# Third SAGE round: residual rows loaded one pair ahead into a two-pair ring laid over the hidden-layer buffer, with the sync queue's loads and stores reordered

A Trainium2 kernel in raw Bass, reviewed for correctness before it was run.

## The reference

~~~python
import numpy as np
import jax
import jax.numpy as jnp
def _softmax(x, axis=-1):
    return jax.nn.softmax(x, axis=axis)
def _gelu(x):
    return jax.nn.gelu(x, approximate=True)
def _silu(x):
    return jax.nn.silu(x)
def _sigmoid(x):
    return jax.nn.sigmoid(x)
def _layernorm(x, axis=-1, eps=1e-05):
    m = jnp.mean(x, axis=axis, keepdims=True)
    v = jnp.var(x, axis=axis, keepdims=True)
    return (x - m) / jnp.sqrt(v + eps)
def _scatter_add(tgt, idx, src, axis=0):
    return tgt.at[idx].add(src)
def _segment_sum(src, seg, n):
    return jax.ops.segment_sum(src, seg, n)
kernel_name = 'mk_gnn_resnorm_d4_gnn_r32_1283e8'
def setup_inputs(seed: int=0):
    np.random.seed(seed)
    _w = jnp.asarray
    def _rec_inputs():
        import jax
        import jax.numpy as jnp
        _gk = jax.random.key(seed)
        x = -0.0003713 + 1 * jax.random.normal(jax.random.fold_in(_gk, 1), (50000, 128), jnp.float32)
        src = jax.random.randint(jax.random.fold_in(_gk, 2), (25000,), 0, 50000, jnp.int32)
        dst = jnp.minimum((50000 * jax.random.uniform(jax.random.fold_in(_gk, 3), (25000,)) ** 2.0).astype(jnp.int32), 49999)
        _o = jnp.argsort(dst, stable=True)
        src = src[_o]
        dst = dst[_o]
        edge_attr_16 = 0.000254156 + 0.999948 * jax.random.normal(jax.random.fold_in(_gk, 12), (25000, 16), jnp.float32)
        edge_type_8 = jax.random.randint(jax.random.fold_in(_gk, 14), (25000,), 0, 8, jnp.int32)
        edge_weight = jax.random.uniform(jax.random.fold_in(_gk, 15), (25000,), jnp.float32, 0.0, 0.999998)
        edge_weight1 = jax.random.uniform(jax.random.fold_in(_gk, 16), (25000, 1), jnp.float32, 0.0, 0.999999)
        return (x, src, dst, edge_attr_16, edge_type_8, edge_weight, edge_weight1)
    x, src, dst, edge_attr_16, edge_type_8, edge_weight, edge_weight1 = _rec_inputs()
    def _L0_gnn_setup():
        import jax, jax.numpy as jnp
        import numpy as np
        N_NODES = 3125
        N_EDGES = 50000
        D = 128
        def _sage_conv(x, src, dst, Wl, bl, Wr, n_nodes):
            msg = x[src]
            summed = jax.ops.segment_sum(msg, dst, num_segments=n_nodes)
            cnt = jax.ops.segment_sum(jnp.ones((src.shape[0],), x.dtype), dst, num_segments=n_nodes)
            mean = summed / jnp.maximum(cnt, 1.0)[:, None]
            return mean @ Wl + bl + x @ Wr
        key = jax.random.key(seed)
        ks = jax.random.split(key, 12)
        scale = 1.0 / np.sqrt(D)
        inp = {'x': jax.random.normal(ks[0], (N_NODES, D), jnp.float32), 'edge_index': jax.random.randint(ks[1], (2, N_EDGES), 0, N_NODES, dtype=jnp.int64)}
        for i in range(3):
            inp[f'Wl{i}'] = jax.random.normal(ks[2 + 3 * i], (D, D), jnp.float32) * scale
            inp[f'bl{i}'] = jnp.zeros((D,), jnp.float32)
            inp[f'Wr{i}'] = jax.random.normal(ks[3 + 3 * i], (D, D), jnp.float32) * scale
        return inp
    _L0_gnn_all = _L0_gnn_setup()
    _L0_gnn_in = {k: v for k, v in _L0_gnn_all.items() if k in ('Wl0', 'bl0', 'Wr0', 'Wl1', 'bl1', 'Wr1', 'Wl2', 'bl2', 'Wr2')}
    del _L0_gnn_all
    def _L1_gnn_setup():
        import jax, jax.numpy as jnp
        import numpy as np
        N, E, D_EDGE, D, D_HID = (50000, 25000, 16, 128, 256)
        key = jax.random.key(seed)
        ks = jax.random.split(key, 8)
        x = jax.random.normal(ks[0], (N, D), dtype=jnp.float32)
        edge_index = jax.random.randint(ks[1], (2, E), 0, N, dtype=jnp.int64)
        edge_attr = jax.random.normal(ks[2], (E, D_EDGE), dtype=jnp.float32)
        edge_weight = jax.random.uniform(ks[3], (E, 1), dtype=jnp.float32)
        bond_W = jax.random.normal(ks[4], (D_EDGE, D), dtype=jnp.float32) * (1.0 / np.sqrt(D_EDGE))
        bond_b = jnp.zeros((D,), dtype=jnp.float32)
        eps = jnp.zeros((1,), dtype=jnp.float32)
        W1 = jax.random.normal(ks[5], (D, D_HID), dtype=jnp.float32) * (1.0 / np.sqrt(D))
        b1 = jnp.zeros((D_HID,), dtype=jnp.float32)
        W2 = jax.random.normal(ks[6], (D_HID, D), dtype=jnp.float32) * (1.0 / np.sqrt(D_HID))
        b2 = jnp.zeros((D,), dtype=jnp.float32)
        return {'x': x, 'edge_index': edge_index, 'edge_attr': edge_attr, 'edge_weight': edge_weight, 'bond_W': bond_W, 'bond_b': bond_b, 'eps': eps, 'W1': W1, 'b1': b1, 'W2': W2, 'b2': b2}
    _L1_gnn_all = _L1_gnn_setup()
    _L1_gnn_in = {k: v for k, v in _L1_gnn_all.items() if k in ('bond_W', 'bond_b', 'eps', 'W1', 'b1', 'W2', 'b2')}
    del _L1_gnn_all
    def _L2_gnn_setup():
        import jax, jax.numpy as jnp
        import numpy as np
        N, C, E, T = (3125, 128, 18750, 128)
        EPS = 1e-05
        def gcn_conv(x, edge_index, edge_weight, W, b, improved_fill=2.0):
            n = x.shape[0]
            xw = x @ W
            loop = jnp.arange(n)
            row = jnp.concatenate([edge_index[0], loop])
            col = jnp.concatenate([edge_index[1], loop])
            ew = jnp.concatenate([edge_weight, jnp.full((n,), improved_fill, edge_weight.dtype)])
            deg = jax.ops.segment_sum(ew, col, num_segments=n)
            dinv = jnp.where(deg > 0, deg ** (-0.5), 0.0)
            norm = dinv[row] * ew * dinv[col]
            msg = xw[row] * norm[:, None]
            agg = jax.ops.segment_sum(msg, col, num_segments=n)
            return agg + b
        def layer_norm(x, g, b):
            mu = jnp.mean(x, axis=-1, keepdims=True)
            var = jnp.mean((x - mu) ** 2, axis=-1, keepdims=True)
            return (x - mu) * jax.lax.rsqrt(var + EPS) * g + b
        key = jax.random.key(seed)
        ks = jax.random.split(key, 16)
        s = 1.0 / np.sqrt(C)
        return {'x': jax.random.normal(ks[0], (N, C), jnp.float32), 'edge_index': jax.random.randint(ks[1], (2, E), 0, N, jnp.int64), 'edge_weight': jax.random.uniform(ks[2], (E,), jnp.float32), 't': jax.random.normal(ks[3], (T,), jnp.float32), 'W1': jax.random.normal(ks[4], (C, C), jnp.float32) * s, 'b1': jnp.zeros((C,), jnp.float32), 'g1': jnp.ones((C,), jnp.float32), 'be1': jnp.zeros((C,), jnp.float32), 'W2': jax.random.normal(ks[5], (C, C), jnp.float32) * s, 'b2': jnp.zeros((C,), jnp.float32), 'g2': jnp.ones((C,), jnp.float32), 'be2': jnp.zeros((C,), jnp.float32), 'Wt': jax.random.normal(ks[6], (T, C), jnp.float32) * (1.0 / np.sqrt(T)), 'bt': jnp.zeros((C,), jnp.float32)}
    _L2_gnn_all = _L2_gnn_setup()
    _L2_gnn_in = {k: v for k, v in _L2_gnn_all.items() if k in ('t', 'W1', 'b1', 'g1', 'be1', 'W2', 'b2', 'g2', 'be2', 'Wt', 'bt')}
    del _L2_gnn_all
    def _L3_gnn_setup():
        import jax, jax.numpy as jnp
        import numpy as np
        N = 3125
        E = 50000
        R = 8
        D = 128
        def _rel_conv(h, W, loop_w, b, src, dst, etype, relu):
            h_rel = jnp.einsum('ni,rio->rno', h, W)
            msg = h_rel[etype, src]
            agg = jax.ops.segment_sum(msg, dst, num_segments=h.shape[0])
            out = agg + h @ loop_w + b
            return jax.nn.relu(out) if relu else out
        key = jax.random.key(seed)
        ks = jax.random.split(key, 10)
        feats = jax.random.normal(ks[0], (N, D), dtype=jnp.float32)
        src = jax.random.randint(ks[1], (E,), 0, N, dtype=jnp.int32)
        dst = jax.random.randint(ks[2], (E,), 0, N, dtype=jnp.int32)
        etype = jax.random.randint(ks[3], (E,), 0, R, dtype=jnp.int32)
        s = 0.05
        W1 = jax.random.normal(ks[4], (R, D, D), dtype=jnp.float32) * s
        loop_w1 = jax.random.normal(ks[5], (D, D), dtype=jnp.float32) * s
        b1 = jnp.zeros((D,), dtype=jnp.float32)
        W2 = jax.random.normal(ks[6], (R, D, D), dtype=jnp.float32) * s
        loop_w2 = jax.random.normal(ks[7], (D, D), dtype=jnp.float32) * s
        b2 = jnp.zeros((D,), dtype=jnp.float32)
        return {'feats': feats, 'W1': W1, 'loop_w1': loop_w1, 'b1': b1, 'W2': W2, 'loop_w2': loop_w2, 'b2': b2, 'src': src, 'dst': dst, 'etype': etype}
    _L3_gnn_all = _L3_gnn_setup()
    _L3_gnn_in = {k: v for k, v in _L3_gnn_all.items() if k in ('W1', 'loop_w1', 'b1', 'W2', 'loop_w2', 'b2')}
    del _L3_gnn_all
    return {'x': x, 'src': src, 'dst': dst, 'edge_attr_16': edge_attr_16, 'edge_type_8': edge_type_8, 'edge_weight': edge_weight, 'edge_weight1': edge_weight1, 'L0_gnn_Wl0': _L0_gnn_in['Wl0'], 'L0_gnn_bl0': _L0_gnn_in['bl0'], 'L0_gnn_Wr0': _L0_gnn_in['Wr0'], 'L0_gnn_Wl1': _L0_gnn_in['Wl1'], 'L0_gnn_bl1': _L0_gnn_in['bl1'], 'L0_gnn_Wr1': _L0_gnn_in['Wr1'], 'L0_gnn_Wl2': _L0_gnn_in['Wl2'], 'L0_gnn_bl2': _L0_gnn_in['bl2'], 'L0_gnn_Wr2': _L0_gnn_in['Wr2'], 'L1_gnn_bond_W': _L1_gnn_in['bond_W'], 'L1_gnn_bond_b': _L1_gnn_in['bond_b'], 'L1_gnn_eps': _L1_gnn_in['eps'], 'L1_gnn_W1': _L1_gnn_in['W1'], 'L1_gnn_b1': _L1_gnn_in['b1'], 'L1_gnn_W2': _L1_gnn_in['W2'], 'L1_gnn_b2': _L1_gnn_in['b2'], 'L2_gnn_t': _L2_gnn_in['t'], 'L2_gnn_W1': _L2_gnn_in['W1'], 'L2_gnn_b1': _L2_gnn_in['b1'], 'L2_gnn_g1': _L2_gnn_in['g1'], 'L2_gnn_be1': _L2_gnn_in['be1'], 'L2_gnn_W2': _L2_gnn_in['W2'], 'L2_gnn_b2': _L2_gnn_in['b2'], 'L2_gnn_g2': _L2_gnn_in['g2'], 'L2_gnn_be2': _L2_gnn_in['be2'], 'L2_gnn_Wt': _L2_gnn_in['Wt'], 'L2_gnn_bt': _L2_gnn_in['bt'], 'L3_gnn_W1': _L3_gnn_in['W1'], 'L3_gnn_loop_w1': _L3_gnn_in['loop_w1'], 'L3_gnn_b1': _L3_gnn_in['b1'], 'L3_gnn_W2': _L3_gnn_in['W2'], 'L3_gnn_loop_w2': _L3_gnn_in['loop_w2'], 'L3_gnn_b2': _L3_gnn_in['b2']}
def reference(x, src, dst, edge_attr_16, edge_type_8, edge_weight, edge_weight1, L0_gnn_Wl0, L0_gnn_bl0, L0_gnn_Wr0, L0_gnn_Wl1, L0_gnn_bl1, L0_gnn_Wr1, L0_gnn_Wl2, L0_gnn_bl2, L0_gnn_Wr2, L1_gnn_bond_W, L1_gnn_bond_b, L1_gnn_eps, L1_gnn_W1, L1_gnn_b1, L1_gnn_W2, L1_gnn_b2, L2_gnn_t, L2_gnn_W1, L2_gnn_b1, L2_gnn_g1, L2_gnn_be1, L2_gnn_W2, L2_gnn_b2, L2_gnn_g2, L2_gnn_be2, L2_gnn_Wt, L2_gnn_bt, L3_gnn_W1, L3_gnn_loop_w1, L3_gnn_b1, L3_gnn_W2, L3_gnn_loop_w2, L3_gnn_b2):
    import jax
    import jax.numpy as jnp
    def _L0_gnn_ref(x, edge_index, Wl0, bl0, Wr0, Wl1, bl1, Wr1, Wl2, bl2, Wr2):
        import jax, jax.numpy as jnp
        import numpy as np
        N_NODES = 3125
        N_EDGES = 50000
        D = 128
        def _sage_conv(x, src, dst, Wl, bl, Wr, n_nodes):
            msg = x[src]
            summed = jax.ops.segment_sum(msg, dst, num_segments=n_nodes)
            cnt = jax.ops.segment_sum(jnp.ones((src.shape[0],), x.dtype), dst, num_segments=n_nodes)
            mean = summed / jnp.maximum(cnt, 1.0)[:, None]
            return mean @ Wl + bl + x @ Wr
        src, dst = (edge_index[0], edge_index[1])
        n = x.shape[0]
        layers = [(Wl0, bl0, Wr0), (Wl1, bl1, Wr1), (Wl2, bl2, Wr2)]
        h = x
        for Wl, bl, Wr in layers[:-1]:
            h = _sage_conv(h, src, dst, Wl, bl, Wr, n)
            h = jax.nn.relu(h)
        Wl, bl, Wr = layers[-1]
        return _sage_conv(h, src, dst, Wl, bl, Wr, n)
    def _L1_gnn_ref(x, edge_index, edge_attr, edge_weight, bond_W, bond_b, eps, W1, b1, W2, b2):
        import jax, jax.numpy as jnp
        import numpy as np
        N, E, D_EDGE, D, D_HID = (50000, 25000, 16, 128, 256)
        edge_emb = edge_attr @ bond_W + bond_b
        src = edge_index[0]
        dst = edge_index[1]
        message = jax.nn.gelu(x[src] + edge_emb, approximate=False) * edge_weight
        agg = jax.ops.segment_sum(message, dst, num_segments=x.shape[0])
        h = (1.0 + eps) * x + agg
        h = jax.nn.relu(h @ W1 + b1)
        return h @ W2 + b2
    def _L2_gnn_ref(x, edge_index, edge_weight, t, W1, b1, g1, be1, W2, b2, g2, be2, Wt, bt):
        import jax, jax.numpy as jnp
        import numpy as np
        N, C, E, T = (3125, 128, 18750, 128)
        EPS = 1e-05
        def gcn_conv(x, edge_index, edge_weight, W, b, improved_fill=2.0):
            n = x.shape[0]
            xw = x @ W
            loop = jnp.arange(n)
            row = jnp.concatenate([edge_index[0], loop])
            col = jnp.concatenate([edge_index[1], loop])
            ew = jnp.concatenate([edge_weight, jnp.full((n,), improved_fill, edge_weight.dtype)])
            deg = jax.ops.segment_sum(ew, col, num_segments=n)
            dinv = jnp.where(deg > 0, deg ** (-0.5), 0.0)
            norm = dinv[row] * ew * dinv[col]
            msg = xw[row] * norm[:, None]
            agg = jax.ops.segment_sum(msg, col, num_segments=n)
            return agg + b
        def layer_norm(x, g, b):
            mu = jnp.mean(x, axis=-1, keepdims=True)
            var = jnp.mean((x - mu) ** 2, axis=-1, keepdims=True)
            return (x - mu) * jax.lax.rsqrt(var + EPS) * g + b
        h = gcn_conv(x, edge_index, edge_weight, W1, b1)
        h = layer_norm(jax.nn.relu(h), g1, be1)
        h = h + jax.nn.relu(t @ Wt + bt)
        h = gcn_conv(h, edge_index, edge_weight, W2, b2)
        h = layer_norm(jax.nn.relu(h), g2, be2)
        return h
    def _L3_gnn_ref(feats, W1, loop_w1, b1, W2, loop_w2, b2, src, dst, etype):
        import jax, jax.numpy as jnp
        import numpy as np
        N = 3125
        E = 50000
        R = 8
        D = 128
        def _rel_conv(h, W, loop_w, b, src, dst, etype, relu):
            h_rel = jnp.einsum('ni,rio->rno', h, W)
            msg = h_rel[etype, src]
            agg = jax.ops.segment_sum(msg, dst, num_segments=h.shape[0])
            out = agg + h @ loop_w + b
            return jax.nn.relu(out) if relu else out
        h = _rel_conv(feats, W1, loop_w1, b1, src, dst, etype, relu=True)
        h = _rel_conv(h, W2, loop_w2, b2, src, dst, etype, relu=False)
        return h
    edge_index = jnp.stack([src, dst])
    x = _layernorm(x + _L0_gnn_ref(x, edge_index, L0_gnn_Wl0, L0_gnn_bl0, L0_gnn_Wr0, L0_gnn_Wl1, L0_gnn_bl1, L0_gnn_Wr1, L0_gnn_Wl2, L0_gnn_bl2, L0_gnn_Wr2), axis=-1)
    x = _layernorm(x + _L1_gnn_ref(x, edge_index, edge_attr_16, edge_weight1, L1_gnn_bond_W, L1_gnn_bond_b, L1_gnn_eps, L1_gnn_W1, L1_gnn_b1, L1_gnn_W2, L1_gnn_b2), axis=-1)
    x = _layernorm(x + _L2_gnn_ref(x, edge_index, edge_weight, L2_gnn_t, L2_gnn_W1, L2_gnn_b1, L2_gnn_g1, L2_gnn_be1, L2_gnn_W2, L2_gnn_b2, L2_gnn_g2, L2_gnn_be2, L2_gnn_Wt, L2_gnn_bt), axis=-1)
    x = _layernorm(x + _L3_gnn_ref(x, L3_gnn_W1, L3_gnn_loop_w1, L3_gnn_b1, L3_gnn_W2, L3_gnn_loop_w2, L3_gnn_b2, src, dst, edge_type_8), axis=-1)
    return x
_drawn_inputs = setup_inputs
def setup_inputs(seed=0):
    import zlib
    import numpy as np
    out = dict(_drawn_inputs(seed))
    spreads = {'L0_gnn_bl0': (0.0, 0.1),
     'L0_gnn_bl1': (0.0, 0.1),
     'L0_gnn_bl2': (0.0, 0.1),
     'L1_gnn_bond_b': (0.0, 0.715),
     'L1_gnn_b1': (0.0, 0.1),
     'L1_gnn_b2': (0.0, 0.1),
     'L2_gnn_b1': (0.0, 0.1),
     'L2_gnn_g1': (1.0, 0.2),
     'L2_gnn_be1': (0.0, 0.1),
     'L2_gnn_b2': (0.0, 0.1),
     'L2_gnn_g2': (1.0, 0.2),
     'L2_gnn_be2': (0.0, 0.1),
     'L2_gnn_bt': (0.0, 0.1),
     'L3_gnn_b1': (0.0, 0.1),
     'L3_gnn_b2': (0.0, 0.1)}
    factors = {}
    for name, (base, spread) in spreads.items():
        noise = np.random.default_rng([zlib.crc32(name.encode()), seed]).standard_normal(out[name].shape)
        drawn = base * np.exp(spread * noise) if base else spread * noise
        out[name] = jnp.asarray(drawn.astype(out[name].dtype))
    for name, factor in factors.items():
        out[name] = (out[name] * factor).astype(out[name].dtype)
    return out
~~~

## The kernel before

This version passed the check below.

Parts that the change does not touch are left out, as marked.

~~~python
from contextlib import ExitStack
import concourse.bass as bass
from concourse import mybir
F32 = mybir.dt.float32
F16 = mybir.dt.float16
I32 = mybir.dt.int32
U16 = mybir.dt.uint16
ALU = mybir.AluOpType
ACT = mybir.ActivationFunctionType
AX = mybir.AxisListType
P = 128
N, E, D = 50000, 25000, 128
TILES = -(-E // P)
LAST = E - (TILES - 1) * P
BATCH = 7
BATCHES = TILES // BATCH
RING = 4
HALF = 512
PAIR = 2 * HALF
ROWS = HALF // P
LW = 2
WORD = 1 << 16
NPAIR = -(-N // PAIR)
NHALF = 2 * NPAIR
BLOCKS = PAIR // P
TOP = N - PAIR
EVERY = 3
GROUP = 2
MORE = 2
AHEAD = RING - 1
REL = 8
LATER = 2
DE = 16
HT = TILES // 2
GROUPS = -(-TILES // GROUP)
TURNS = BATCHES // RING
EPS = 1e-5
assert TILES % BATCH == 0 and BATCHES % RING == 0 and TILES % 2 == 0
SAGE, GIN, GCN, RGCN = "sage", "gin", "gcn", "rgcn"
class Round:
# ... lines 41 to 46 left out
class StepSemaphores:
    PAIRS = ("loaded", "put", "feature_stored", "residual", "scaled_stored", "dinv_loaded")
    NAMES = ("taken", "high", "low", "every", "out", "feature", "rows", "rows_copied", "turned", "turn_copied", "agg",
# ... lines 50 to 52 left out
    def __init__(self, shared, totals, part, rel):
# ... lines 54 to 67 left out
        self.rows_done = one("rows", NHALF)
        self.rows_copied = one("rows_copied", NHALF)
        self.turned = one("turned", NHALF, rows or two)
        self.turn_copied = one("turn_copied", NHALF, rows or two)
        self.agg_done = one("agg", NHALF, rows and not rel)
        self.feature_stored = pair("feature_stored", 16 * NPAIR, not last or two)
        self.scaled_stored = pair("scaled_stored", 16 * NPAIR, gin)
        self.scaled = one("scaled", NPAIR, gin or part == 4)
        self.dinv_loaded = pair("dinv_loaded", 16 * NPAIR, gcn)
        self.gain_step, self.gained = one("gain_step", NPAIR, gcn), one("gained", NPAIR, gcn)
# ... lines 78 to 85 left out
        self.weighed = one("weighed_edges", BATCHES + 1, gin)
        self.res_loaded = pair("residual", 16 * NPAIR, last and part != 4)
        self.bn_done = one("bn", NHALF, last)
        self.var_done = one("var", NPAIR, last)
# ... lines 90 to 101 left out
ROUNDS = [
    Round(SAGE, 0, "x", "s1", relu=True),
    Round(SAGE, 1, "s1", "s2", relu=True),
    Round(SAGE, 2, "s2", "x1", res="x", norm=True),
    Round(GIN, 0, "x1", "x2", res="x1", norm=True),
    Round(GCN, 1, "s1", "s2", relu=True, norm=True),
# ... lines 108 to 111 left out
NROUNDS = len(ROUNDS)
def part_of(rd):
    return {(SAGE, 0): 0, (SAGE, 1): 1, (SAGE, 2): 2, (RGCN, 1): 1, (RGCN, 2): 2, (GIN, 0): 3, (GCN, 1): 4, (GCN, 2): 5}[rd.kind, rd.layer]
def build_gnn(nc, A, out_ap, rounds=ROUNDS):
    ctx = ExitStack()
    with ctx:
        def sb(name, shape, dt=F32):
            return ctx.enter_context(nc.sbuf_tensor(name, shape, dt))
        def ps(name, shape):
            return ctx.enter_context(nc.psum_tensor(name, shape, F32))
        def sem(name):
            return ctx.enter_context(nc.semaphore(name))
        def flat(ap):
            return ap.rearrange("p a d -> p (a d)")
        dram = {"x": A["x"], "out": out_ap}
        feature = [nc.dram_tensor(f"feature{k}", (NHALF, P, HALF), F32, kind="Internal").ap() for k in range(2)]
        list2_dram = nc.dram_tensor("list2_scratch", (NHALF + 1, LW), U16, kind="Internal").ap()
        for name in ("s1", "s2", "x1", "x2", "x3"):
            dram[name] = nc.dram_tensor(f"node_{name}", (N, D), F32, kind="Internal").ap()
        type_dram = nc.dram_tensor("type_scratch", (BATCHES, BATCH * P), F16, kind="Internal").ap()
        dinv_dram = nc.dram_tensor("dinv_scratch", (NHALF, HALF), F32, kind="Internal").ap()
        raw = sb("raw", [P, RING * BATCH, D])
        msg = sb("msg", [P, TILES, 2 * D], F16)
        edge_v = sb("edge_v", [P, BATCH, D])
        attr_now = sb("attr_now", [P, P])
        src_i = sb("src_i", [P, TILES], I32)
        dst_f = sb("dst_f", [P, TILES])
        ew = sb("ew", [P, TILES])
        ew1 = sb("ew1", [P, TILES])
        type_in = sb("type_in", [P, RING, BATCH * P], F16)
        ecol = sb("ecol", [P, TILES, 4], F16)
        onehot = sb("onehot", [P, 2 * EVERY + MORE * GROUP, HALF], F16)
        h_in = sb("h_in", [P, BLOCKS, D])
        h_t = sb("h_t", [P, 2, HALF])
        agg_t = sb("agg_t", [P, 2, HALF])
        res_in = sb("res_in", [P, BLOCKS, D])
        u = sb("u", [P, BLOCKS, D])
        v_ring = sb("v_ring", [P, 2 * BLOCKS, D])
        v, o2 = v_ring[:, 0:BLOCKS, :], v_ring[:, BLOCKS:2 * BLOCKS, :]
        o = sb("o", [P, BLOCKS, D])
        hid = sb("hid", [P, 2, 2, HALF])
        more_masked = sb("more_masked", [P, REL - 4, HALF])
        masked = [hid[:, k // 2, k % 2, :] for k in range(4)] + [more_masked[:, k, :] for k in range(REL - 4)]
        total = hid[:, 0, :, :].rearrange("p q (k d) -> p (q k) d", d=D)
        stats = [sb(f"stats{n}", [P, BLOCKS, 6]) for n in range(2)]
        mv = [sb(f"mv{n}", [P, BLOCKS, 2]) for n in range(2)]
        std = [sb(f"std{n}", [P, BLOCKS]) for n in range(2)]
        eps_col = sb("eps_col", [P, 1])
        rstd = [sb(f"rstd{n}", [P, BLOCKS]) for n in range(2)]
        nmr = [sb(f"nmr{n}", [P, BLOCKS]) for n in range(2)]
        deg = sb("deg", [P, NHALF * 4])
        inv_e = sb("inv_e", [P, TILES])
        sage_bias = sb("sage_bias", [P, 3])
        dinv = sb("dinv", [P, NHALF * 4])
        w = sb("w", [P, REL + 1, D])
        bond = sb("bond", [P, BATCH, D])
        bias = sb("bias", [P, D])
        gain = sb("gain", [P, D])
        shift = sb("shift", [P, D])
        b1_col = sb("b1_col", [P, 2])
        one_eps = sb("one_eps", [P, 1])
        t_col = sb("t_col", [P, 1])
        t_rep = sb("t_rep", [P, P])
        bt = sb("bt", [P, D])
        col_i = h_t[:, 0, :].bitcast(I32)
        lane_i = agg_t[:, 0, 0:2 * P].bitcast(I32)
        odd_i = agg_t[:, 1, 0:2 * NPAIR + 2].bitcast(I32)
        row_i = sb("row_i", [P, 1], I32)
        base_i = sb("base_i", [P, NHALF], I32)
        colf = sb("colf", [P, P])
        rowf = sb("rowf", [P, 1])
        iota = sb("iota", [P, HALF], F16)
# ... lines 184 to 188 left out
        words = lists2[:, :].bitcast(I32)
        dst_i = flat(res_in[:, 0:2, :])[:, 0:TILES].bitcast(I32)
        etype_f = flat(o[:, 2:4, :])[:, 0:TILES]
        etype_i = flat(res_in[:, 2:4, :])[:, 0:TILES].bitcast(I32)
        dst_rows = res_in[0:HT, 4:6, :].bitcast(I32)
        before, diag = (edge_v[:, k, :] for k in range(2))
        touch = edge_v[0:HT, 3:7, 0:NHALF]
        list2_f = sb("list2_f", [NHALF + 1, LW])
        list2_rows = sb("list2_rows", [NHALF + 1, LW], U16)
        whole = sb("whole", [NHALF, 1], I32)
        tile_no, odd_f = flat(v[:, 2:4, :])[:, 0:TILES], flat(v[:, 4:6, :])[:, 0:2 * NPAIR + 2]
        chosen, mirror = t_rep[0:NHALF, 0:NHALF + 1], bt[:, :]
        RUN = 2 * P
        tiles_dst = flat(v[0:HT, 0:2, :])
        same, run = hid[0:HT, 0, 0, 0:RUN], hid[0:HT, 0, 0, RUN:2 * RUN]
        tiles_back, same_back = hid[0:HT, 0, 1, 0:RUN], hid[0:HT, 0, 1, RUN:2 * RUN]
        run_back, run_ones = hid[0:HT, 1, 0, 0:RUN], hid[0:HT, 1, 0, RUN:2 * RUN]
        ends = hid[0:HT, 1, 1, 0:4 * HT]
        earlier_m, later_m = (more_masked[0:HT, k, 0:2 * TILES].rearrange("p (q t) -> p q t", q=2) for k in range(2))
        run_wide = more_masked[0:HT, 2, :].rearrange("p (k e) -> p k e", e=P)
        equal = more_masked[0:HT, 3, 0:TILES]
        back_sb = more_masked[:, 3, TILES:2 * TILES]
        at_first, at_last = flat(o2[:, 0:2, :])[:, 0:TILES], flat(o2[:, 2:4, :])[:, 0:TILES]
        t_max, t_min = sb("t_max", [HT, 2]), sb("t_min", [HT, 2])
        col = [sb(f"setup_col{k}", [P, 1]) for k in range(8)]
# ... lines 214 to 225 left out
        QUARTERS = ((0, 4), (4, BATCH))
# ... lines 227 to 231 left out
        shift_parts = more_masked[0:3, 3, 0:2 * D].bitcast(F16)
        two_ident = hid[:, 1, 0, 0:P]
        turned_rows = [more_masked[:, 1 + a, :] for a in range(2)]
        dinv_row = h_t
# ... lines 236 to 290 left out
        S = [StepSemaphores(shared, totals, part_of(rd), rd.kind == RGCN) for rd in rounds]
        weights_in = sem("weights_in")
        weights_of = [16 * len(round_weights(rd)) if rd.kind != SAGE else 0 for rd in rounds]
        R = [RoundSemaphores(weights_in, sum(weights_of[:r]), sem(f"oh_ready{r}"), sem(f"oh_used{r}"))
             for r in range(len(rounds))]
        def is_zero(it):
            return isinstance(it, int) and it == 0
        def is_last(it):
            return isinstance(it, int) and it == NPAIR - 1
        def exists(it):
            return not isinstance(it, int) or 0 <= it < NPAIR
        def packed(entries, kind):
            return nc.values_load_multi_w_load_instructions(
                entries, engines=[kind], min_val=0, max_val=(1 << 31) - 1,
                skip_runtime_bounds_check_because="entries that the setup computes and clamps")[1]
        def group_of(eng, word):
            return eng.snap((word & (WORD - 1)).with_bounds(min_val=0, max_val=WORD - 1))
# ... lines 308 to 325 left out
        def tile_ap(buf, t, lo=None, hi=None):
            s = buf[:, bass.ds(t, 1), :] if lo is None else buf[:, bass.ds(t, 1), lo:hi]
            return flat(s)
        def half_of(it, a):
            return (0 if isinstance(it, int) and it == NPAIR - 1 else it * (-PAIR) + TOP) + a * HALF
        def half_rows(d, it, a):
            return d[bass.ds(half_of(it, a), HALF), :].rearrange("(p b) d -> p (b d)", b=ROWS)
        def rows_of(d, base):
            return d[bass.ds(base, PAIR), :].rearrange("(a p b) d -> p a (b d)", p=P, b=ROWS)
        def by_half(buf):
            return buf.rearrange("p (a b) d -> p a (b d)", b=ROWS)
        def half_buf(buf, a):
            return flat(buf[:, ROWS * a:ROWS * (a + 1), :])
        def half_block(d, it, a):
            return d[bass.ds(it * 2 + a, 1), :, :].rearrange("o p c -> p (o c)")
        def wait(eng, counted, value):
            if not isinstance(value, int) or value > 0:
                eng.wait_ge(counted.semaphore, value + counted.base)
        def run_steps(eng, step, end=NPAIR - 1, begin=2, extra=1):
# ... lines 345 to 354 left out
        def pair_list(eng, kind, row):
            first, second, third = packed(words[0:1, bass.ds(row, 3)], kind)
            i1 = group_of(eng, second)
            return ((tile_in(eng, first), group_of(eng, first), i1),
# ... lines 359 to 365 left out
        def single_list(eng, kind, row):
            first, second = packed(words[0:1, bass.ds(row, 2)], kind)
            return tile_in(eng, first), group_of(eng, first), group_of(eng, second)
        def batch_list(eng, kind, pair):
            end, begin = packed(words[0:1, bass.ds(pair * 2 - 1, 2)], kind)
            return batch_in_word(eng, begin), batch_in_word(eng, end)
        def early_batches(eng, kind, body):
# ... lines 373 to 380 left out
        def _(sp):
# ... lines 382 to 394 left out
            sp.wait_ge(types_ready, 1)
            sp.dma_start(type_dram.rearrange("b (j e) -> (b j) e", e=P).rearrange("(q t) e -> t q e", q=2), type_rows
                         ).then_inc(types_stored, 16)
            def sage(r, rd, k):
                q = S[r]
                features = feature[0 if k == 1 else 1]
                source_rows, res_rows = dram["x" if k in (1, 2) else rd.source], dram[rd.res or "x"]
                def load(it, a):
                    if not exists(it):
                        return
                    wait(sp, q.out_done if k else q.turned, it * 2 + (a - 1))
                    if k in (1, 2):
                        sp.dma_start(half_buf(h_in, a), half_block(features, it, a)).then_inc(q.loaded[a].semaphore, 16)
                    else:
                        sp.dma_start(half_buf(h_in, a), half_rows(source_rows, it, a)).then_inc(q.loaded[a].semaphore, 16)
                    if k >= 4:
                        wait(sp, q.feature_done, it * 2 + (a - 1))
                        sp.dma_start(dinv_row[:, a, :], dinv_dram[bass.ds(it * 2 + a, 1), :].partition_broadcast(P)
                                     ).then_inc(q.dinv_loaded[a].semaphore, 16)
                    if k == 2 and rd.kind == RGCN:
                        wait(sp, q.rows_copied, it * 2 + (a - 1))
                        sp.dma_start(half_buf(res_in, a), half_rows(res_rows, it, a)).then_inc(q.res_loaded[a].semaphore, 16)
                def residual(it, a):
                    if not exists(it):
                        return
                    wait(sp, q.sum_made if k == 5 else q.rows_copied, it * 2 + (a - 1))
                    sp.dma_start(half_buf(res_in, a), half_rows(res_rows, it, a)).then_inc(q.res_loaded[a].semaphore, 16)
                def store_scaled(it):
                    if not exists(it):
                        return
                    for a in range(2):
                        if isinstance(it, int) and it == NPAIR - 1:
                            wait(sp, q.scaled_stored[a], 16 * it)
                    wait(sp, q.scaled, it + 1)
                    for a in range(2):
                        sp.dma_start(half_rows(dram["s1"], it, a), half_buf(u, a)).then_inc(q.scaled_stored[a].semaphore, 16)
                def store_feature(it, a):
                    if exists(it):
                        wait(sp, q.feature_done, it * 2 + (a + 1))
                        sp.dma_start(half_block(feature[k], it, a), half_buf(u, a)).then_inc(q.feature_stored[a].semaphore, 16)
                def next_weights():
                    if r + 1 == len(rounds) or rounds[r + 1].kind == SAGE:
                        return
                    wait(sp, q.rows_done, NHALF)
                    if k == 4:
                        wait(sp, q.gained, NPAIR)
                    for dst_ap, src_ap in round_weights(rounds[r + 1]):
                        sp.dma_start(dst_ap, src_ap).then_inc(R[r + 1].weights_in, 16)
                def store_turned(it, a):
                    if exists(it):
                        wait(sp, q.turn_copied, it * 2 + (a + 1))
                        sp.dma_start(half_block(feature[0], it, a), turned_rows[a]
                                     ).then_inc(q.feature_stored[a].semaphore, 16)
                def store_table(it, a):
                    if not exists(it):
                        return
                    if isinstance(it, int) and it == NPAIR - 1 and a == 0:
                        next_weights()
                    if isinstance(it, int) and it == NPAIR - 1:
                        for a_ in range(2):
                            wait(sp, q.stored[a_], 16 * it)
                    wait(sp, q.rows_copied, it * 2 + (a + 1))
                    sp.dma_start(half_rows(dram[rd.out], it, a), half_buf(o, a)).then_inc(q.stored[a].semaphore, 16)
                def store_rows(it):
                    if not exists(it):
                        return
                    if isinstance(it, int) and it == NPAIR - 1:
                        next_weights()
                    for a in range(2):
                        if isinstance(it, int) and it == NPAIR - 1:
                            wait(sp, q.stored[a], 16 * it)
                    wait(sp, q.scaled if k == 4 else q.normed2 if k == 5 else q.normed, it + 1)
                    for a in range(2):
                        sp.dma_start(half_rows(dram[rd.out], it, a), half_buf(o, a)).then_inc(q.stored[a].semaphore, 16)
                def step(it):
                    load(it + 1, 0)
                    if k == 3:
                        residual(it, 0)
                        load(it + 1, 1)
                        residual(it, 1)
                        store_scaled(it - 2)
                        store_rows(it - 1)
                        return
                    if k >= 4:
                        load(it + 1, 1)
                        store_rows(it - 3)
                        if k == 5:
                            residual(it - 1, 0)
                            residual(it - 1, 1)
                            store_turned(it - 4, 1)
                            store_turned(it - 3, 0)
                        return
                    if k == 2 and rd.kind == SAGE:
                        residual(it, 0)
                        load(it + 1, 1)
                        residual(it, 1)
                        store_rows(it - 1)
                        return
                    if k == 0:
                        store_feature(it - 1, 1)
                        store_table(it - 1, 0)
                    elif k == 1:
                        store_feature(it, 0)
                        store_table(it - 1, 1)
                    load(it + 1, 1)
                    if k == 0:
                        store_feature(it, 0)
                        store_table(it - 1, 1)
                    elif k == 1:
                        store_feature(it, 1)
                        store_table(it, 0)
                    else:
                        store_rows(it - 1)
                if k >= 4:
                    sp.wait_ge(dinv_stored, 16)
                load(0, 0)
                load(0, 1)
                if r == 1:
                    for dst_ap, src_ap in bond_weights:
                        sp.dma_start(dst_ap, src_ap).then_inc(bond_in, 16)
                if k == 3:
                    sp.wait_ge(dinv_copied, 1)
                    sp.dma_start(dinv_dram, h_t[0:NHALF, 0, :]).then_inc(dinv_stored, 16)
                run_steps(sp, step, NPAIR - 2, begin=4 if k >= 4 else 2, extra=4 if k == 5 else 3 if k == 4 else 1)
                if k == 3:
                    store_scaled(NPAIR - 1)
                if k < 2:
                    for a in range(2):
                        wait(sp, q.feature_stored[a], 16 * NPAIR)
            for dst_ap, src_ap in sage_weights:
                sp.dma_start(dst_ap, src_ap).then_inc(sage_weights_in, 16)
            for r, rd in enumerate(rounds):
                s = R[r]
                if r:
                    all_stored(sp, r - 1)
                if rd.kind == SAGE:
                    sage(r, rd, rd.layer)
                    continue
                sage(r, rd, part_of(rd))
            all_stored(sp, len(rounds) - 1)
        @block.gpsimd
        def _(pool):
            nc.gpsimd.iota(col_i[:, :], pattern=[[1, ROWS], [ROWS, P]], base=0, channel_multiplier=0).then_inc(iotas, 1)
            nc.gpsimd.iota(lane_i[:, :], pattern=[[1, 2 * P]], base=0, channel_multiplier=0).then_inc(iotas, 1)
            nc.gpsimd.iota(odd_i[:, :], pattern=[[2, NPAIR + 1], [4, 2]], base=-1, channel_multiplier=0).then_inc(iotas, 1)
# ... lines 540 to 584 left out
            def sage(r, src_d, rel, weight):
# ... lines 586 to 588 left out
                def hand_over(e):
                    slot = e % RING
                    pool.wait_ge(gathered[slot], 16 * (per_batch[r] * (e // RING + 1) + landed_before[r]))
                    if rel:
# ... lines 593 to 595 left out
                        return
                    if e == 0 and r == 0:
                        pool.wait_ge(inv_ready, 1)
                    mine = raw[:, slot * BATCH:(slot + 1) * BATCH, :]
# ... lines 600 to 628 left out
        def _(act):
            PT = mybir.EngineType.Activation
            act.wait_ge(lists_in, 16)
            act.wait_ge(sage_weights_in, 16 * len(sage_weights))
            def sage(r, k, rel):
                q = S[r]
                def gelu(e):
                    wait_apart(act, q.emb_used, 2 * e + 4)
                    nc.scalar.activation(flat(edge_v[:, :, :]), flat(edge_v[:, :, :]), ACT.Gelu
                                         ).then_inc(q.gelu_done.semaphore, 1)
                def batch(e):
                    if k == 3:
                        wait_apart(act, q.weighed, e + 1)
                        nc.scalar.activation(msg[:, bass.ds(e * BATCH, BATCH), 0:D], edge_v[:, :, :], ACT.Copy
                                             ).then_inc(q.hi_done.semaphore, 1)
                        gelu(e + 1)
# ... lines 645 to 655 left out
                    nc.scalar.activation(msg[:, bass.ds(e * BATCH, BATCH), 0:D],
                                         raw[:, bass.ds((e % RING) * BATCH, BATCH), :], ACT.Copy).then_inc(q.hi_done.semaphore, 1)
                def batches(it):
                    if rel or k == 3:
# ... lines 660 to 697 left out
                def table_out(it, a):
# ... lines 699 to 701 left out
                    wait(act, q.stored[a], it * 16)
                    nc.scalar.activation(half_buf(o, a), (p_dense if rel else p_wide)[:, a, :], ACT.Copy).then_inc(q.rows_copied.semaphore, 1)
                def deviation(it):
                    if exists(it):
# ... lines 706 to 723 left out
                def relu_out(it, a):
                    if exists(it):
                        wait_apart(act, q.rows_done, it * 2 + (a + 1))
                        nc.scalar.activation(flat(v_ring[:, bass.ds((it % 2) * BLOCKS + 4 * a, 4), :]), p_dense[:, a, :], ACT.Relu
                                             ).then_inc(q.rows_copied.semaphore, 1)
                def normalise_rows(it):
                    if not exists(it):
# ... lines 731 to 835 left out
        def _(pe):
            PT = mybir.EngineType.PE
# ... lines 838 to 872 left out
            def sage(r, k, rel):
# ... lines 874 to 931 left out
                def items(it, a, these):
                    t0, i0, i1 = these[:3]
                    wait(pe, q.feature_done if k or rel else q.agg_done, it * 2 + (a - 1))
                    wait_apart(pe, q.every_ready, it * 2 + (a + 1))
                    for j in range(EVERY):
# ... lines 937 to 984 left out
                def biased_rows(it, a):
                    if not exists(it):
                        return
                    wait(pe, q.rows_copied, it * 2 + (a - 1))
                    nc.tensor.matmul(p_dense[:, a, :], ones_half, bias_parts, start=True, stop=True, skip_group_check=True)
                    wait(pe, q.hidden_done, it * 4 + (2 * a + 2))
# ... lines 991 to 995 left out
                def layer_rows(it, a):
                    if not exists(it):
                        return
                    wait(pe, q.rows_copied, it * 2 + (a - 1))
                    nc.tensor.matmul(p_dense[:, a, :], ones_half, bias_parts, start=True, stop=True, skip_group_check=True)
                    wait(pe, q.feature_done, it * 2 + (a + 1))
# ... lines 1002 to 1005 left out
                def residual_sum(it, a):
# ... lines 1007 to 1009 left out
                    nc.tensor.matmul(p_wide[:, a, :], ones_half, shift_parts, start=True, stop=True, skip_group_check=True)
                    wait(pe, q.res_loaded[a], it * 16 + 16)
                    nc.tensor.matmul(p_wide[:, a, :], ident[:, :], half_buf(res_in, a), start=False, stop=True,
                                     skip_group_check=True).then_inc(q.sum_made.semaphore, 1)
# ... lines 1014 to 1021 left out
                def rows(it, a):
                    if not exists(it):
                        return
                    wait(pe, q.feature_done, it * 2 + (a + 1))
                    wait(pe, q.rows_copied, it * 2 + (a - 1))
                    for b in range(4):
                        if k < 2 and not rel:
# ... lines 1029 to 1113 left out
        def _(dve):
            PT = mybir.EngineType.DVE
            V = nc.vector
# ... lines 1117 to 1262 left out
            def sage_round(r, k, rel):
                q, rounds_s = S[r], R[r]
                def embedded_sum(e):
                    wait_apart(dve, q.batch_in, e + 1)
                    for part, (j0, j1) in enumerate(QUARTERS):
                        wait_apart(dve, q.emb_done, 2 * e + (part + 1))
                        V.tensor_tensor(
                            edge_v[:, j0:j1, :], raw[:, bass.ds((e % RING) * BATCH + j0, j1 - j0), :],
                            embedded[part][:, 0:(j1 - j0) * D].rearrange("p (j d) -> p j d", d=D), ALU.add
                            ).then_inc(q.emb_used.semaphore, 1)
                def masks(e, part):
# ... lines 1274 to 1276 left out
                    for m in range(REL):
                        wait(dve, q.masked_used, e * (2 * REL) + (part * REL + m + 1))
                        V.scalar_tensor_tensor(
                            out=masked[m][:, cols],
                            in0=flat(type_in[:, bass.ds(e % RING, 1), j0 * P:j1 * P]), scalar=float(m),
                            in1=p_wide[:, part, cols], op0=ALU.is_equal, op1=ALU.mult
                            ).then_inc(q.masked_done.semaphore, 1)
                def low_part(e, part):
                    j0, j1 = QUARTERS[part]
                    wait(dve, q.hi_done, e * 2 + (part + 1))
                    V.tensor_tensor(msg[:, bass.ds(e * BATCH + j0, j1 - j0), D:2 * D],
                                    related[part][:, 0:(j1 - j0) * D].rearrange("p (j d) -> p j d", d=D),
                                    msg[:, bass.ds(e * BATCH + j0, j1 - j0), 0:D], ALU.subtract
                                    ).then_inc(q.lo_done.semaphore, 1)
                def batch(e):
                    if k == 3:
                        wait_apart(dve, q.hi_done, e + 1)
                        V.tensor_tensor(msg[:, bass.ds(e * BATCH, BATCH), D:2 * D], edge_v[:, :, :],
                                        msg[:, bass.ds(e * BATCH, BATCH), 0:D], ALU.subtract
                                        ).then_inc(q.lo_done.semaphore, 1)
                        wait_apart(dve, q.lo_done, e + 1)
# ... lines 1298 to 1305 left out
                    wait(dve, q.hi_done, e + 1)
                    V.tensor_tensor(msg[:, bass.ds(e * BATCH, BATCH), D:2 * D],
                                    raw[:, bass.ds((e % RING) * BATCH, BATCH), :],
                                    msg[:, bass.ds(e * BATCH, BATCH), 0:D], ALU.subtract).then_inc(q.lo_done.semaphore, 1)
                def compare(it, a, slot, t):
                    return V.tensor_scalar(tile_ap(onehot, slot), iota[:, :], dst_f[:, bass.ds(t, 1)],
                                           negbase[:, bass.ds(it * 2 + a, 1)], ALU.subtract, ALU.is_equal)
                def first_onehots(it, a, t0):
                    if k:
# ... lines 1315 to 1328 left out
                def next_items(it):
                    if not exists(it + 1):
                        if exists(it):
                            more_onehots(it, 1, single_list(dve, PT, it * 2 + 1))
                        return None, None, None
                    if rel or k == 3:
                        these, (now, after) = odd_list(dve, PT, it * 2 + 1)
                        if rel:
# ... lines 1337 to 1348 left out
                    return after[:3], after[3], ahead
                def onehots(it, these):
                    if not rel:
                        first_onehots(it, 0, these[0])
                    more_onehots(it, 0, these)
                def batches_ahead(these):
                    if these:
                        each_batch(dve, *these, batch)
                def sums(it, a):
                    if k or rel or not exists(it):
                        return
                    wait(dve, q.turned, it * 2 + (a + 1))
                    wait(dve, q.out_done, it * 2 + (a - 1))
                    V.tensor_copy(agg_t[:, a, :], p_agg[:, a, :]).then_inc(q.agg_done.semaphore, 1)
                def degrees(it, a):
                    if k != 2 or rel or not exists(it):
                        return
                    wait_apart(dve, q.out_done, it * 2 + (a + 1))
                    V.tensor_reduce(deg[:, bass.ds(it * BLOCKS + 4 * a, 4)],
                                    p_dense[:, a, 0:16].rearrange("p (b c) -> p b c", c=4)[:, :, 0:3], AX.X, ALU.add)
                def add(it, a):
                    if k < 2 or not exists(it):
                        return
                    wait(dve, q.rows_done, it * 2 + (a + 1))
                    wait(dve, q.res_loaded[a], it * 16 + 16)
                    if a == 0:
                        wait(dve, q.normed, it - 1)
                    V.tensor_tensor(v_ring[:, bass.ds((it % 2) * BLOCKS + 4 * a, 4), :],
                                    (p_dense if rel or k == 3 else p_wide)[:, a, :].rearrange("p (b d) -> p b d", d=D),
                                    res_in[:, 4 * a:4 * a + 4, :], ALU.add).then_inc(q.rows_copied.semaphore, 1)
                def statistics(it, a):
                    if k < 2 or not exists(it):
                        return
                    wait_apart(dve, q.rows_copied, it * 2 + (a + 1))
                    for b in range(4 * a, 4 * a + 4):
                        last = V.bn_stats(stats[0][:, b, :], tile_ap(v_ring, (it % 2) * BLOCKS + b))
                    last.then_inc(q.bn_done.semaphore, 1)
                    if a == 1:
                        wait_apart(dve, q.bn_done, it * 2 + 2)
                        for b in range(BLOCKS):
                            last = V.bn_aggr(mv[0][:, b, :], stats[0][:, b, :])
                        last.then_inc(q.var_done.semaphore, 1)
                def scale_and_move(it):
                    if k < 2 or not exists(it):
                        return
                    wait(dve, q.std_done, it + 1)
                    wait(dve, q.normed, it)
                    V.reciprocal(rstd[0][:, :], std[0][:, :]).then_inc(q.rstd_done.semaphore, 1)
                    wait(dve, q.rstd_done, it + 1)
                    V.scalar_tensor_tensor(out=nmr[0][:, :], in0=mv[0][:, :, 0:1].rearrange("p b o -> p (b o)"),
                                           scalar=-1.0, in1=rstd[0][:, :], op0=ALU.mult, op1=ALU.mult
                                           ).then_inc(q.moved.semaphore, 1)
                def scaled_sums(it, a):
                    if not exists(it):
                        return
                    wait(dve, q.out_done, it * 2 + (a + 1))
                    wait(dve, q.dinv_loaded[a], it * 16 + 16)
# ... lines 1406 to 1408 left out
                def wide(row):
                    return row[:, :].unsqueeze(1).to_broadcast([P, BLOCKS, D])
                def gain_pass(it):
                    if not exists(it):
# ... lines 1413 to 1415 left out
                def shift(it):
                    if exists(it):
                        wait(dve, q.gain_step, it + 1)
                        wait(dve, q.scaled, it)
                        V.tensor_tensor(res_in[:, :, :], u[:, :, :], wide(bt), ALU.add).then_inc(q.gained.semaphore, 1)
                        return
                def total_and_statistics(it):
# ... lines 1423 to 1429 left out
                    wait_apart(dve, q.gained, it + 1)
                    for b in range(BLOCKS):
                        last = V.bn_stats(stats[1][:, b, :], total[:, b, :])
                    last.then_inc(q.bn2.semaphore, 1)
                    wait_apart(dve, q.bn2, it + 1)
                    for b in range(BLOCKS):
                        last = V.bn_aggr(mv[1][:, b, :], stats[1][:, b, :])
                    last.then_inc(q.var2.semaphore, 1)
# ... lines 1438 to 1476 left out
                def scale_rows(it):
# ... lines 1478 to 1482 left out
                    V.tensor_tensor(u[:, :, :], o[:, :, :],
                                    dinv[:, bass.ds(it * BLOCKS, BLOCKS)].unsqueeze(2).to_broadcast([P, BLOCKS, D]),
                                    ALU.mult).then_inc(q.scaled.semaphore, 1)
                def gin_step(it):
# ... lines 1487 to 1606 left out
def kernel(**inputs):
# ... lines 1608 to 1633 left out
    for name, a in laid.items():
        arrays[f"in_{name}"] = a
        aps[name] = nc.dram_tensor(f"in_{name}", a.shape, _mybir.dt.from_np(a.dtype), kind="ExternalInput").ap()
    out = nc.dram_tensor("out", (N, D), F32, kind="ExternalOutput").ap()
# ... lines 1638 to 1640 left out
~~~

## The change

In the last SAGE layer the residual rows went through the single-pair buffer `res_in`, so each residual load had to wait for the previous pair's add. The change lays a ring of two pairs, `res_ring`, over `hid`, which this round does not use, and loads the residual of pair `it + 1` during step `it`. It also moves the load of the next pair's first half of `h_in` ahead of the row store in the sync queue. The vector engine's add then finds its residual already in SBUF.

~~~diff
--- before.py
+++ after.py
@@ -152,8 +152,9 @@
         hid = sb("hid", [P, 2, 2, HALF])
         more_masked = sb("more_masked", [P, REL - 4, HALF])
         masked = [hid[:, k // 2, k % 2, :] for k in range(4)] + [more_masked[:, k, :] for k in range(REL - 4)]
         total = hid[:, 0, :, :].rearrange("p q (k d) -> p (q k) d", d=D)
+        res_ring = hid[:, :, :, :].rearrange("p s q (k d) -> p (s q k) d", d=D)
         stats = [sb(f"stats{n}", [P, BLOCKS, 6]) for n in range(2)]
         mv = [sb(f"mv{n}", [P, BLOCKS, 2]) for n in range(2)]
         std = [sb(f"std{n}", [P, BLOCKS]) for n in range(2)]
         eps_col = sb("eps_col", [P, 1])
@@ -418,8 +419,15 @@
                     if not exists(it):
                         return
                     wait(sp, q.sum_made if k == 5 else q.rows_copied, it * 2 + (a - 1))
                     sp.dma_start(half_buf(res_in, a), half_rows(res_rows, it, a)).then_inc(q.res_loaded[a].semaphore, 16)
+                def ring_residual(it, a):
+                    if not exists(it):
+                        return
+                    wait(sp, q.rows_copied, it * 2 + (a - 3))
+                    wait(sp, q.res_loaded[a], it * 16)
+                    sp.dma_start(flat(res_ring[:, bass.ds((it % 2) * BLOCKS + 4 * a, 4), :]),
+                                 half_rows(res_rows, it, a)).then_inc(q.res_loaded[a].semaphore, 16)
                 def store_scaled(it):
                     if not exists(it):
                         return
                     for a in range(2):
@@ -466,8 +474,15 @@
                     wait(sp, q.scaled if k == 4 else q.normed2 if k == 5 else q.normed, it + 1)
                     for a in range(2):
                         sp.dma_start(half_rows(dram[rd.out], it, a), half_buf(o, a)).then_inc(q.stored[a].semaphore, 16)
                 def step(it):
+                    if k == 2 and rd.kind == SAGE:
+                        load(it + 1, 1)
+                        ring_residual(it + 1, 0)
+                        ring_residual(it + 1, 1)
+                        load(it + 2, 0)
+                        store_rows(it - 1)
+                        return
                     load(it + 1, 0)
                     if k == 3:
                         residual(it, 0)
                         load(it + 1, 1)
@@ -482,14 +497,8 @@
                             residual(it - 1, 0)
                             residual(it - 1, 1)
                             store_turned(it - 4, 1)
                             store_turned(it - 3, 0)
-                        return
-                    if k == 2 and rd.kind == SAGE:
-                        residual(it, 0)
-                        load(it + 1, 1)
-                        residual(it, 1)
-                        store_rows(it - 1)
                         return
                     if k == 0:
                         store_feature(it - 1, 1)
                         store_table(it - 1, 0)
@@ -508,8 +517,12 @@
                 if k >= 4:
                     sp.wait_ge(dinv_stored, 16)
                 load(0, 0)
                 load(0, 1)
+                if k == 2 and rd.kind == SAGE:
+                    ring_residual(0, 0)
+                    ring_residual(0, 1)
+                    load(1, 0)
                 if r == 1:
                     for dst_ap, src_ap in bond_weights:
                         sp.dma_start(dst_ap, src_ap).then_inc(bond_in, 16)
                 if k == 3:
@@ -1372,11 +1385,13 @@
                     wait(dve, q.rows_done, it * 2 + (a + 1))
                     wait(dve, q.res_loaded[a], it * 16 + 16)
                     if a == 0:
                         wait(dve, q.normed, it - 1)
-                    V.tensor_tensor(v_ring[:, bass.ds((it % 2) * BLOCKS + 4 * a, 4), :],
+                    place_now = bass.ds((it % 2) * BLOCKS + 4 * a, 4)
+                    V.tensor_tensor(v_ring[:, place_now, :],
                                     (p_dense if rel or k == 3 else p_wide)[:, a, :].rearrange("p (b d) -> p b d", d=D),
-                                    res_in[:, 4 * a:4 * a + 4, :], ALU.add).then_inc(q.rows_copied.semaphore, 1)
+                                    res_in[:, 4 * a:4 * a + 4, :] if rel or k == 3 else res_ring[:, place_now, :],
+                                    ALU.add).then_inc(q.rows_copied.semaphore, 1)
                 def statistics(it, a):
                     if k < 2 or not exists(it):
                         return
                     wait_apart(dve, q.rows_copied, it * 2 + (a + 1))
~~~

## The check

The check is the build for the chip, then a run in the instruction-level simulator with its race detector on. The run must end, and the outputs must be finite and agree with the reference within bounds. The ways it can end:

A. it passes
B. a data race: two accesses to the same memory (SBUF, PSUM or DRAM) that nothing orders, a PSUM bank conflict among them
C. a semaphore race: a wait that different increments can meet, or an increment or clear that is not ordered with a wait and can change what the wait sees
D. deadlock or hang: instructions wait on each other for ever, whether the build finds the cycle, the simulator stops, or the run times out
E. NaN or inf turns up in an output or on the way
F. wrong values: finite, but they differ from the reference by more than the check allows
G. a read of memory that was never written or still holds another tile's data, or an access out of bounds
H. the build refuses the kernel: no space, an operand or instruction that the hardware rules do not allow, or a check of the builder such as low-precision accumulation
I. the chip stops the program with an error

## The review, before the run

**Ring geometry.** `hid` is [P, 2, 2, 512], and `res_ring` views it as [P, 16, 128] with uniform stride 128. A slot is `(it % 2) * BLOCKS + 4 * a`, size 4, with BLOCKS = 8, so the largest end is 8 + 4 + 4 = 16. The DMA moves [P, 512] fp32 on both sides. Block b of half a holds the same rows as before in `res_in`. Each slot is filled completely before it is read.

**Slot reuse.** `ring_residual(it, a)` overwrites what `add(it - 2, a)` read. The add increments `rows_copied` once per half, so that read is finished at count 2(it-2)+a+1 = 2·it+a-3. This matches `wait(sp, q.rows_copied, it * 2 + (a - 3))`. For pairs 0 and 1 the value is at most 0 and the wait is skipped, which is right because both slots are free.

**Residual semaphore.** Two DMAs in flight on one semaphore could satisfy the add's wait early, as the Trainium skill's page "DMA: Bandwidth & Descriptors" explains. `wait(sp, q.res_loaded[a], it * 16)` lets the previous DMA of that half land first. The add's `it * 16 + 16` therefore has one meaning. There are 49 increments of 16 per half, as declared.

**Other owners of `hid`.** The setup scratch is finished before round 2, since SP passes `all_stored(sp, r - 1)` first. Round 1's stores depend on PE, DVE and ACT work that follows setup. GIN's hidden layer comes next. Its `h_in` load follows the round-2 stores, which follow `normed`, which follows every add. `total` and `masked` belong to later rounds. `two_ident` could not have survived GIN in any case, so it must be written after it.

**Last pair.** `half_of` needs a Python int for pair 48, because 48976 - 48·1024 is negative. The SP loop ends before NPAIR - 2 = 47, so `ring_residual(it + 1)` reaches at most 47 at run time, and pair 48 comes from the unrolled step 47. `load(it + 2, 0)` can reach 48 inside the loop. For k = 2 it uses `half_block`, block 96 of 98, and never `half_of`, so it is in range.

**`h_in` reuse.** `load(it + 2, 0)` waits for `out_done` ≥ 2·it+3, which is out(it+1, 0), the last reader of that half. Every half is loaded once: `load(1, 0)` in the preamble, then (it+1, 1) and (it+2, 0) in each step.

**Deadlock.** This deserves the least trust. `store_rows(it - 1)` now sits behind out(it+1, 0), where before it sat behind out(it, 1). `normalise(it)` presumably needs that store, because `o` is single.
- When SP blocks there, the store of it-2 has been issued. So the stores do not hold up normalise(it-1), nor `scale_and_move(it)` and `add(it + 1, 0)`, which wait for `normed` ≥ it.
- Out(it+1, 0) needs feature(it), the one-hots of it+1 and at most rows(it). rows(it) needs add(it-1). None of these needs store(it-1).
- feature(it) must precede normalise(it) on ACT, because normalise depends on it.
- A cycle would need ACT to put normalise(it) before message batches that pair it+1 requires. The ACT step order is not shown. `batches_ahead` and `next_items` on DVE, and the store lag of one step, indicate that batches for it+1 are prepared by step it and that normalise(it) falls in step it+1.

**Preamble and tail.** `load(1, 0)` waits for out(0, 0), which of this round's SP loads needs only load(0, 0); the weights were loaded earlier and the gathers are on another queue. Step 48 stores pair 47 and step 49 stores pair 48. Loads past pair 48 are dropped by `exists`.

**Build.** The SP DMA now has a dynamic SBUF destination as well as a dynamic DRAM source. Dynamic slices that are rearranged afterwards already occur, and the offset lies in the free dimension, not the partition dimension. The add keeps one PSUM and one SBUF input.

**Other users of `add`.** RGCN and k = 3 keep `res_in`. The second GCN round adds its residual in PE's `residual_sum`. Values and operation order are unchanged, so numerics are the same.

Chances: A 83%, B 4%, C 1%, D 6%, E 0.5%, F 2%, G 1%, H 2%, I 0.5%.

Forecast: A

## The result

The version passed the check.

## An earlier try

An earlier version of this change failed with a semaphore race:

~~~text
SemaphoreRace: DVE (I-25728) waits for semaphore $170 residual0 >= 16, which can be met by SP (I-348) (incremented it to 16) and also by SP (I-354) (incremented it to 32): on hardware the wait may pass after either.
~~~

From that version to this one:

~~~diff
--- before.py
+++ after.py
@@ -418,18 +418,19 @@
                 def residual(it, a):
                     if not exists(it):
                         return
                     wait(sp, q.sum_made if k == 5 else q.rows_copied, it * 2 + (a - 1))
                     sp.dma_start(half_buf(res_in, a), half_rows(res_rows, it, a)).then_inc(q.res_loaded[a].semaphore, 16)
                 def ring_residual(it, a):
                     if not exists(it):
                         return
                     wait(sp, q.rows_copied, it * 2 + (a - 3))
+                    wait(sp, q.res_loaded[a], it * 16)
                     sp.dma_start(flat(res_ring[:, bass.ds((it % 2) * BLOCKS + 4 * a, 4), :]),
                                  half_rows(res_rows, it, a)).then_inc(q.res_loaded[a].semaphore, 16)
                 def store_scaled(it):
                     if not exists(it):
                         return
                     for a in range(2):
                         if isinstance(it, int) and it == NPAIR - 1:
                             wait(sp, q.scaled_stored[a], 16 * it)
                     wait(sp, q.scaled, it + 1)
~~~

## Which parts matter

Each of these was run through the same check:

- the change without its part at lines 1376 to 1378 (from `V.tensor_tensor(v_ring[:, bass.ds((it % 2) * BLOCKS + 4 * a, 4), :],`) of the kernel before: read memory that it had not written, or went out of bounds ("RuntimeError: Attempt to read data for sbuf tensor res_in (id: 20) accessed memory that's partially uninitialized")

## Why

**The residual semaphore.** The earlier try and this version differ by one line in `ring_residual`: `wait(sp, q.res_loaded[a], it * 16)`.

In the kernel before, ordering came for free. `residual(it, a)` waited for `rows_copied` at 2·it + a - 1, which is the add of pair it-1, half a. That add had itself waited for `res_loaded` at 16·it. So the previous DMA on that semaphore had landed before the next was issued.

The ring moves the slot-reuse wait back by one pair, to `wait(sp, q.rows_copied, it * 2 + (a - 3))`. For pair 1, half 0, that value is -1, and `wait` skips a Python int that is not positive. SP issues `ring_residual(0, 0)` in the preamble and `ring_residual(1, 0)` in step 0. Between them lie waits for `out_done` in `load(1, 0)` and `load(1, 1)`, and these say nothing of the residual DMA.

Both DMAs then count on `residual0`, and the add of pair 0 waits for 16. This is what the tool reported: a wait for 16 that can be met by the increment to 16 and also by the one to 32. Later pairs have the same gap. For pair 2, half 0, the reuse wait is 1, which shows `add(0, 0)` done and says nothing of the DMA of pair 1, so that DMA may still be in flight.

With the added line, the DMA of pair `it` is issued only after all `it` earlier ones on its half have landed. The add's `it * 16 + 16` then has one meaning. Halves 0 and 1 have separate semaphores, so two loads can still overlap.

**Slot reuse.** A slot is reused every second pair. `ring_residual(it, a)` overwrites what `add(it - 2, a)` read. That add raises `rows_copied` to 2·(it-2) + a + 1, which equals 2·it + a - 3. A constant of `a - 5` would leave this wait one pair short of that read (not run).

**Reader and writer of the same place.** The DMA writes `(it % 2) * BLOCKS + 4 * a`, and `place_now` in the add is the same expression. The two sides had to move together. With the add left on `res_in`, the check stopped on a read of `res_in` that is partially uninitialised, since this round no longer fills that buffer. "Partially" fits the setup views laid over some of its blocks.

**The `h_in` load.** `load(it + 2, 0)` waits for `out_done` at 2·it + 3, that is, `out` of pair it+1, half 0. The relation inside `load` is unchanged; only its place on the SP queue moved. It may run to pair 48 inside a loop because this round reads `half_block`, where pair 48 starts at block 96 of 98. `half_rows` would not allow that: 48976 - 48·1024 is -176, so `half_of` needs a Python int there. `ring_residual` reaches only one pair ahead.

**Row stores.** In the SP queue, `store_rows(it - 1)` now stands after `load(it + 2, 0)`, so after `out` of pair it+1, half 0. Before, it stood after `out` of pair it, half 1. The run ended, so no cycle closes.

**Not settled.** The lines that show the order of work on ACT and PE are left out, so the proof against a deadlock is the pass itself. The same holds for other users of `hid` in the omitted lines: the race detector was silent, but the ordering cannot all be quoted. No run left out the reuse wait or the new queue order on its own.

## On a chip

The Trainium skill's page "DMA: Bandwidth & Descriptors" says up to 16 engines post a DMA's increments one by one, and reports stale reads on trn2 when two DMAs in flight shared a semaphore; the code's added wait keeps the residual DMAs of one half apart, so this hazard is closed by a line rather than by simulator timing. No chip run is shown, so whether the deeper prefetch hides the residual load on hardware stays open.

## The review in hindsight

The forecast of A was right. The deciding step was the residual semaphore: the review saw that two DMAs in flight on one semaphore could satisfy the add early, and named `wait(sp, q.res_loaded[a], it * 16)` as the line that prevents it. The earlier try without that line was stopped with a semaphore race on that wait.

Its slot-reuse arithmetic, 2·it + a - 3, also holds. It noted that this wait is skipped for pairs 0 and 1 "because both slots are free", but did not add that the skip is what leaves the first two DMAs unordered without the second wait.

The deadlock part used "presumably" and an inference about ACT's step order. That was marked as the least trusted place, and the lines that would settle it are left out.

## What to carry to other kernels

When a prefetch is made one trip deeper, look at what the old slot-reuse wait ordered besides the slot. Here it had also kept two DMAs from being in flight on one semaphore at once. Count the values for the first trips, where reuse waits are skipped, and either make each DMA wait for the previous one's full count or give each slot in flight its own semaphore, as the Trainium skill's page "DMA: Bandwidth & Descriptors" advises; the wait for the slot's last reader is still needed beside either. When a load moves to a new buffer, move every reader in the same change, or the reader meets memory that the load no longer fills.
